# A change to a kernel

A Trainium2 kernel in Tile for eight cores. Each change is traced through the code before it is run; then its result is given, and at the end why.

## The reference

~~~python
import numpy as np
import jax
import jax.numpy as jnp
def _softmax(x, axis=-1):
    return jax.nn.softmax(x, axis=axis)
def _gelu(x):
    return jax.nn.gelu(x, approximate=True)
def _silu(x):
    return jax.nn.silu(x)
def _sigmoid(x):
    return jax.nn.sigmoid(x)
def _layernorm(x, axis=-1, eps=1e-05):
    m = jnp.mean(x, axis=axis, keepdims=True)
    v = jnp.var(x, axis=axis, keepdims=True)
    return (x - m) / jnp.sqrt(v + eps)
def _scatter_add(tgt, idx, src, axis=0):
    return tgt.at[idx].add(src)
def _segment_sum(src, seg, n):
    return jax.ops.segment_sum(src, seg, n)
kernel_name = 'mk_xattn_ffn_d1_seqx_r4_953d0d'
def setup_float32(seed: int=0):
    np.random.seed(seed)
    _w = jnp.asarray
    def _rec_inputs():
        import jax
        import jax.numpy as jnp
        _rk = jax.random.key(0)
        x = 7.22e-05 + 1 * jax.random.normal(jax.random.fold_in(_rk, 1), (16, 256, 256), jnp.float32)
        _lenS = 256 - jax.random.randint(jax.random.fold_in(_rk, 7), (16,), 0, max(1, 256 // 4) + 1, jnp.int32)
        _lenS2 = 256 - jax.random.randint(jax.random.fold_in(_rk, 8), (16,), 0, max(1, 256 // 4) + 1, jnp.int32)
        fside_BxSxS_0 = 4.13588e-05 + 0.999923 * jax.random.normal(jax.random.fold_in(_rk, 11), (16, 256, 256), jnp.float32)
        _ctx_1024P = jax.random.normal(jax.random.fold_in(_rk, 12), (16, 16, 256), jnp.float32)
        _ctx_1024c = jax.random.dirichlet(jax.random.fold_in(_rk, 512), 0.3 * jnp.ones((16,), jnp.float32), (16, 256))
        _ctx_1024t = jnp.einsum('bsk,bkd->bsd', _ctx_1024c, _ctx_1024P)
        _ctx_1024t = _ctx_1024t * jax.lax.rsqrt(jnp.mean(jnp.square(_ctx_1024t)) + 1e-12) * 0.953939
        ctx_1024 = -0.000761806 + 0.999296 * (_ctx_1024t + 0.3 * jax.random.normal(jax.random.fold_in(_rk, 612), (16, 256, 256), jnp.float32))
        return (x, fside_BxSxS_0, ctx_1024)
    x, fside_BxSxS_0, ctx_1024 = _rec_inputs()
    def _L0_xattn_setup():
        import jax, jax.numpy as jnp
        import numpy as np
        DIM = 256
        HEADS = 16
        HEAD_DIM = DIM // HEADS
        B, N1, N2, SLOTS = (8, 256, 256, 64)
        key = jax.random.key(0)
        ks = jax.random.split(key, 12)
        s = 1.0 / np.sqrt(DIM)
        return {'x1': jax.random.normal(ks[0], (B, N1, DIM), dtype=jnp.float32), 'x2': jax.random.normal(ks[1], (B, N2, DIM), dtype=jnp.float32), 'memory_k': jax.random.normal(ks[2], (B, SLOTS, DIM), dtype=jnp.float32), 'memory_v': jax.random.normal(ks[3], (B, SLOTS, DIM), dtype=jnp.float32), 'Wq': jax.random.normal(ks[4], (DIM, DIM), dtype=jnp.float32) * s, 'bq': jnp.zeros((DIM,), dtype=jnp.float32), 'Wk': jax.random.normal(ks[5], (DIM, DIM), dtype=jnp.float32) * s, 'bk': jnp.zeros((DIM,), dtype=jnp.float32), 'Wv': jax.random.normal(ks[6], (DIM, DIM), dtype=jnp.float32) * s, 'bv': jnp.zeros((DIM,), dtype=jnp.float32), 'Wp': jax.random.normal(ks[7], (DIM, DIM), dtype=jnp.float32) * s, 'bp': jnp.zeros((DIM,), dtype=jnp.float32)}
    _L0_xattn_all = _L0_xattn_setup()
    _L0_xattn_in = {k: v for k, v in _L0_xattn_all.items() if k in ('Wq', 'bq', 'Wk', 'bk', 'Wv', 'bv', 'Wp', 'bp')}
    del _L0_xattn_all
    def _L0_ffn_setup():
        import jax, jax.numpy as jnp
        import numpy as np
        B, S, H = (2, 256, 256)
        E, F = (8, 1024)
        GATE_TEMP = 0.1
        key = jax.random.key(0)
        ks = jax.random.split(key, 6)
        s_h = 1.0 / np.sqrt(H)
        s_f = 1.0 / np.sqrt(F)
        return {'hidden_states': jax.random.normal(ks[0], (B, S, H), dtype=jnp.float32), 'w_router': jax.random.normal(ks[1], (H, E), dtype=jnp.float32) * s_h, 'w_gating': jax.random.normal(ks[2], (H, E), dtype=jnp.float32) * s_h, 'w_gate': jax.random.normal(ks[3], (E, H, F), dtype=jnp.float32) * s_h, 'w_up': jax.random.normal(ks[4], (E, H, F), dtype=jnp.float32) * s_h, 'w_down': jax.random.normal(ks[5], (E, F, H), dtype=jnp.float32) * s_f}
    _L0_ffn_all = _L0_ffn_setup()
    _L0_ffn_in = {k: v for k, v in _L0_ffn_all.items() if k in ('w_router', 'w_gating', 'w_gate', 'w_up', 'w_down')}
    del _L0_ffn_all
    return {'x': x, 'fside_BxSxS_0': fside_BxSxS_0, 'ctx_1024': ctx_1024, 'L0_xattn_Wq': _L0_xattn_in['Wq'], 'L0_xattn_bq': _L0_xattn_in['bq'], 'L0_xattn_Wk': _L0_xattn_in['Wk'], 'L0_xattn_bk': _L0_xattn_in['bk'], 'L0_xattn_Wv': _L0_xattn_in['Wv'], 'L0_xattn_bv': _L0_xattn_in['bv'], 'L0_xattn_Wp': _L0_xattn_in['Wp'], 'L0_xattn_bp': _L0_xattn_in['bp'], 'L0_ffn_w_router': _L0_ffn_in['w_router'], 'L0_ffn_w_gating': _L0_ffn_in['w_gating'], 'L0_ffn_w_gate': _L0_ffn_in['w_gate'], 'L0_ffn_w_up': _L0_ffn_in['w_up'], 'L0_ffn_w_down': _L0_ffn_in['w_down']}
def reference_float32(x, fside_BxSxS_0, ctx_1024, L0_xattn_Wq, L0_xattn_bq, L0_xattn_Wk, L0_xattn_bk, L0_xattn_Wv, L0_xattn_bv, L0_xattn_Wp, L0_xattn_bp, L0_ffn_w_router, L0_ffn_w_gating, L0_ffn_w_gate, L0_ffn_w_up, L0_ffn_w_down):
    import jax
    import jax.numpy as jnp
    def _L0_xattn_ref(x1, x2, memory_k, memory_v, Wq, bq, Wk, bk, Wv, bv, Wp, bp):
        import jax, jax.numpy as jnp
        import numpy as np
        DIM = 256
        HEADS = 16
        HEAD_DIM = DIM // HEADS
        B, N1, N2, SLOTS = (8, 256, 256, 64)
        Bn, Nq, C = x1.shape
        H, D = (HEADS, HEAD_DIM)
        scale = D ** (-0.5)
        q = (x1 @ Wq + bq).reshape(Bn, Nq, H, D).transpose(0, 2, 1, 3)
        k = x2 @ Wk + bk
        v = x2 @ Wv + bv
        k = jnp.concatenate([k, memory_k], axis=1)
        v = jnp.concatenate([v, memory_v], axis=1)
        Nkv = k.shape[1]
        k = k.reshape(Bn, Nkv, H, D).transpose(0, 2, 1, 3)
        v = v.reshape(Bn, Nkv, H, D).transpose(0, 2, 1, 3)
        attn = jnp.einsum('bhqd,bhkd->bhqk', q, k) * scale
        attn = jax.nn.softmax(attn, axis=-1)
        out = jnp.einsum('bhqk,bhkd->bhqd', attn, v)
        out = out.transpose(0, 2, 1, 3).reshape(Bn, Nq, C)
        return out @ Wp + bp
    def _L0_ffn_ref(hidden_states, w_router, w_gating, w_gate, w_up, w_down):
        import jax, jax.numpy as jnp
        import numpy as np
        B, S, H = (2, 256, 256)
        E, F = (8, 1024)
        GATE_TEMP = 0.1
        x = hidden_states
        router_probs = jax.nn.softmax(jnp.einsum('bsh,he->bse', x, w_router), axis=-1)
        gate_weights = jax.nn.softmax(jnp.einsum('bsh,he->bse', x, w_gating) / GATE_TEMP, axis=-1)
        g = jnp.einsum('bsh,ehf->ebsf', x, w_gate)
        u = jnp.einsum('bsh,ehf->ebsf', x, w_up)
        h = jax.nn.silu(g) * u
        expert_out = jnp.einsum('ebsf,efh->ebsh', h, w_down)
        cw = router_probs * gate_weights
        cw = cw / (jnp.sum(cw, axis=-1, keepdims=True) + 1e-09)
        out = jnp.einsum('ebsh,bse->bsh', expert_out, cw)
        return out
    x = x + _L0_xattn_ref(_layernorm(x, axis=-1), fside_BxSxS_0, ctx_1024, ctx_1024, L0_xattn_Wq, L0_xattn_bq, L0_xattn_Wk, L0_xattn_bk, L0_xattn_Wv, L0_xattn_bv, L0_xattn_Wp, L0_xattn_bp)
    x = x + _L0_ffn_ref(_layernorm(x, axis=-1), L0_ffn_w_router, L0_ffn_w_gating, L0_ffn_w_gate, L0_ffn_w_up, L0_ffn_w_down)
    return x
_drawn_inputs = setup_float32
def setup_float32(seed=0):
    import zlib
    import numpy as np
    out = dict(_drawn_inputs(seed))
    spreads = {'L0_xattn_bq': (0.0, 0.271),
     'L0_xattn_bk': (0.0, 0.394),
     'L0_xattn_bv': (0.0, 0.1),
     'L0_xattn_bp': (0.0, 0.1)}
    factors = {}
    for name, (base, spread) in spreads.items():
        noise = np.random.default_rng([zlib.crc32(name.encode()), seed]).standard_normal(out[name].shape)
        drawn = base * np.exp(spread * noise) if base else spread * noise
        out[name] = jnp.asarray(drawn.astype(out[name].dtype))
    for name, factor in factors.items():
        out[name] = (out[name] * factor).astype(out[name].dtype)
    return out
def setup_inputs():
    return {k: jnp.asarray(v).astype(jnp.bfloat16) for k, v in setup_float32(0).items()}
def reference(**inputs):
    out = reference_float32(**{k: v.astype(jnp.float32) for k, v in inputs.items()})
    return jax.tree.map(lambda v: v.astype(jnp.bfloat16), out)
~~~

## The kernel

This version passes the check below.

~~~python
import ml_dtypes
import numpy as np
import concourse.bass as bass
from concourse import mybir
BF = mybir.dt.bfloat16
F32 = mybir.dt.float32
ACT = mybir.ActivationFunctionType
ALU = mybir.AluOpType
AX = mybir.AxisListType
ENG = mybir.EngineType
NB = 2
NE = 8
C = 256
FF = 1024
SUM_LO, SUM_HI = 1e-12, 1e12
def input_shard_spec():
    s = (("core_a", "core_b", "hbm"), None, None)
    return {"x": s, "fside_BxSxS_0": s, "ctx_1024": s}
def kernel(tc, ins, outs):
    nc = tc.nc
    x, fs, cx = ins["x"], ins["fside_BxSxS_0"], ins["ctx_1024"]
    out = outs[0]
    const_np = np.eye(128, dtype=np.float32)
    const_dr = nc.inline_tensor(const_np.astype(ml_dtypes.bfloat16), name="const_tab")
    with (
        tc.sbuf_pool(name="const", bufs=1) as cp,
        tc.sbuf_pool(name="wts", bufs=1) as wp,
        tc.sbuf_pool(name="acts", bufs=2) as ap,
        tc.sbuf_pool(name="pt", bufs=2) as ptp,
        tc.sbuf_pool(name="work", bufs=3) as kp,
        tc.sbuf_pool(name="hp", bufs=3) as hp,
        tc.psum_pool(name="ps_gu", bufs=3) as ps_gu,
        tc.psum_pool(name="ps_sc", bufs=4) as ps_sc,
        tc.psum_pool(name="ps_o", bufs=1) as ps_o,
        tc.manual_schedule(engines={ENG.PE, ENG.Activation, ENG.DVE, ENG.Pool}),
    ):
        def bank(shape, dt=F32):
            return ps_gu.tile(shape, dt, name="gu")
        def sbank(shape, dt=F32):
            return ps_sc.tile(shape, dt, name="sc")
        xin, fin, cin = [], [], []
        for b in range(NB):
            xin.append(ap.tile([128, 2, C], BF, name="xin"))
            fin.append(ap.tile([128, 2, C], BF, name="fin"))
            cin.append(ap.tile([128, 2, C], BF, name="cin"))
        const = cp.tile([128, 128], BF, name="const")
        ident = const[:]
        def ldx(eng, dst, src, b):
            eng.dma_start(out=dst[:], in_=src[b].rearrange("(p t) c -> p t c", t=2))
        wraw = {n: cp.tile([128, 2, C], BF, name="raw" + n) for n in ("Wk", "Wq", "Wv")}
        def ldw(eng, n):
            eng.dma_start(out=wraw[n][:], in_=ins["L0_xattn_" + n][:, :].rearrange("(p k) n -> p k n", k=2))
        brow = cp.tile([1, 2, C], BF, name="brow")
        bvB = cp.tile([128, C], BF, name="bvB")
        bpB = cp.tile([128, C], BF, name="bpB")
        wpp = cp.tile([128, 2, C], BF, name="wpp")
        wrt = cp.tile([128, 2, 16], BF, name="wrt")
        wg, wu, wd = [], [], []
        def lde(e):
            g = wp.tile([128, 2, FF], BF, name=f"wg{e}")
            u = wp.tile([128, 2, FF], BF, name=f"wu{e}")
            d = wp.tile([128, 8, C], BF, name=f"wd{e}")
            nc.sync.dma_start(out=g[:], in_=ins["L0_ffn_w_gate"][e].rearrange("(p k) f -> p k f", k=2))
            nc.sync.dma_start(out=u[:], in_=ins["L0_ffn_w_up"][e].rearrange("(p k) f -> p k f", k=2))
            nc.sync.dma_start(out=d[:], in_=ins["L0_ffn_w_down"][e].rearrange("(t p) n -> p t n", p=128))
            wg.append(g); wu.append(u); wd.append(d)
        def zero(eng, t):
            eng.memset(t.bitcast(F32), 0.0)
        one1 = cp.tile([1, 1], BF, name="one1")
        ones = cp.tile([128, 128], BF, name="ones")
        bpad = cp.tile([1, 2, 4, 4, 32], BF, name="bpad")
        mhalf = cp.tile([128, 2], F32, name="mhalf")
        bcol = cp.tile([128, 8], F32, name="bcol")
        wpad = {n: cp.tile([128, 2, 16, 32], BF, name="pad" + n) for n in ("Wk", "Wq")}
        VA = [ap.tile([128, 4, 16, 32], BF, name="va") for _ in range(NB)]
        rsum = cp.tile([128, 4, 4, 4], F32, name="rsum")
        xb = [cp.tile([128, 2, C], F32, name=f"xb{b}") for b in range(NB)]
        nc.gpsimd.dma_start(out=brow[:, 1, :], in_=ins["L0_xattn_bk"][:].unsqueeze(0))
        nc.gpsimd.dma_start(out=brow[:, 0, :], in_=ins["L0_xattn_bq"][:].unsqueeze(0))
        xv = x[0].rearrange("(p t) c -> p t c", t=2)
        nc.sync.dma_start(out=xin[0][:, 0, :], in_=xv[:, 0, :])
        ldx(nc.scalar, fin[0], fs, 0)
        nc.sync.dma_start(out=const[:], in_=const_dr[:, :])
        ldw(nc.scalar, "Wk")
        ldw(nc.sync, "Wq")
        nc.sync.dma_start(out=xin[0][:, 1, :], in_=xv[:, 1, :])
        ldx(nc.sync, cin[0], cx, 0)
        ldw(nc.sync, "Wv")
        nc.sync.dma_start(out=bvB[:], in_=ins["L0_xattn_bv"][:].unsqueeze(0).broadcast_to([128, C]))
        lde(0)
        ldx(nc.sync, xin[1], x, 1)
        ldx(nc.sync, fin[1], fs, 1)
        ldx(nc.sync, cin[1], cx, 1)
        nc.vector.memset(ones[:], 1.0)
        zero(nc.vector, bpad[:])
        nc.vector.memset(bpad[:, 1, :, :, 16:17], 1.0)
        nc.vector.memset(one1[:], 1.0)
        zero(nc.vector, wpad["Wk"][:])
        zero(nc.vector, wpad["Wq"][:])
        zero(nc.gpsimd, VA[0][:, 2:4])
        nc.gpsimd.memset(VA[0][:, 2:4, :, 16:17], 1.0)
        nc.gpsimd.memset(mhalf[:], -0.5)
        def pool_va():
            zero(nc.gpsimd, VA[0][:, 0:2])
            nc.gpsimd.memset(VA[0][:, 0:2, :, 16:17], 1.0)
        def pool_late():
            zero(nc.gpsimd, VA[1][:])
            nc.gpsimd.memset(VA[1][:, :, :, 16:17], 1.0)
            nc.sync.dma_start(out=wpp[:], in_=ins["L0_xattn_Wp"][:, :].rearrange("(i p) n -> p i n", i=2))
            nc.sync.dma_start(out=bpB[:], in_=ins["L0_xattn_bp"][:].unsqueeze(0).broadcast_to([128, C]))
            nc.sync.dma_start(out=wrt[:, :, 0:8], in_=ins["L0_ffn_w_router"][:, :].rearrange("(p k) n -> p k n", k=2))
            nc.sync.dma_start(out=wrt[:, :, 8:16], in_=ins["L0_ffn_w_gating"][:, :].rearrange("(p k) n -> p k n", k=2))
            for e in range(1, NE):
                lde(e)
        late = []
        def run_late():
            while late:
                late.pop(0)()
        def heads(ap2):
            return ap2.rearrange("p (h d) -> p h d", d=16)
        def pr(ap3):
            return ap3.rearrange("p j r -> p (j r)")
        def cp_eng(eng, o, i):
            if eng is nc.scalar:
                eng.copy(o, i)
            else:
                eng.tensor_copy(o, i)
        def bias_a():
            bps = ps_o.tile([128, 8], F32, name="po")
            for i in (1, 0):
                nc.vector.tensor_copy(bpad[:, i, :, :, 0:16], brow[:, i, :].rearrange("p (g j d) -> p g j d", g=4, j=4))
                for g in range(4):
                    nc.tensor.matmul(bps[:, i * 4 + g:i * 4 + g + 1], lhsT=pr(bpad[:, i, g, :, :]),
                                     rhs=one1[:], start=True, stop=True)
            return bps
        def bias_b(bps):
            nc.vector.tensor_copy(bcol[:], bps[:])
        def ln_ops(src, eng=nc.gpsimd):
            st = kp.tile([128, 6], F32, name="ln_st")
            mv = kp.tile([128, 2], F32, name="ln_mv")
            rs = kp.tile([128, 1], F32, name="ln_rs")
            return (mv, rs), [
                lambda: nc.vector.bn_stats(st[:], src()),
                lambda: nc.vector.bn_aggr(mv[:], st[:]),
                lambda: eng.tensor_scalar(rs[:], mv[:, 1:2], 1e-5, None, op0=ALU.add),
                lambda: nc.gpsimd.tensor_tensor(rs[:], rs[:], mhalf[:, 0:1], op=ALU.pow),
            ]
        def ln_a(src):
            st, ops = ln_ops(lambda: src, nc.vector)
            for fn in ops:
                fn()
            return st
        def ln_b(eng, dst, src, mv, rs):
            eng.tensor_scalar(dst, src, mv[:, 0:1], rs[:], op0=ALU.subtract, op1=ALU.mult)
        def tr_in(src, tp):
            for k in range(2):
                nc.tensor.transpose(tp[:, k, :], src.rearrange("p (c k) -> p k c", k=2)[:, k, :], ident)
        QT, KT = {}, {}
        class Prep:
            def __init__(self, b):
                self.b = b
                QT[b] = ap.tile([128, 4, 256], BF, name="qt")
                KT[b] = ap.tile([128, 4, 512], BF, name="kt")
                self.fT = ap.tile([128, 2, 256], BF, name="fT")
                self.x1 = ap.tile([128, 2, C], BF, name="x1")
                self.xT = ap.tile([128, 2, 256], BF, name="x1T")
                self.st = {}
                self.pm = bank
            def f_t(self, eng):
                tp = self.pm([128, 2, 2, 128], BF)
                for t in range(2):
                    tr_in(fin[self.b][:, t, :], tp[:, t])
                for k in range(2):
                    cp_eng(eng, self.fT[:, k, :].rearrange("p (t q) -> p t q", t=2), tp[:, :, k, :])
            def ln1(self, t):
                self.st[t] = ln_a(xin[self.b][:, t, :])
            def ln1_ops(self, t):
                self.st[t], ops = ln_ops(lambda: xin[self.b][:, t, :])
                return ops
            def ln2(self, t, eng):
                ln_b(eng, self.x1[:, t, :], xin[self.b][:, t, :], *self.st[t])
            def x_t(self, t, eng):
                tp = self.pm([128, 2, 128], BF)
                tr_in(self.x1[:, t, :], tp)
                cp_eng(eng, self.xT[:, :, t * 128:(t + 1) * 128], tp[:])
            def ctx_v(self, eng):
                for t in range(2):
                    cp_eng(eng, VA[self.b][:, 2 + t, :, 0:16], heads(cin[self.b][:, t, :]))
            def ctx_k(self, gp, n, eng):
                tp = self.pm([128, n, 2, 128], BF)
                for i in range(n):
                    for t in range(2):
                        nc.tensor.transpose(tp[:, i, t, :], pr(VA[self.b][:, 2 + t, 4 * (gp + i):4 * (gp + i) + 4, :]), ident)
                cp_eng(eng, KT[self.b][:, gp:gp + n, 256:512], tp[:].rearrange("p g t q -> p g (t q)"))
            def k(self, g, eng):
                p = self.pm([128, 256])
                for k in range(2):
                    nc.tensor.matmul(p[:], lhsT=pr(wpad["Wk"][:, k, 4 * g:4 * g + 4, :]), rhs=self.fT[:, k, :],
                                     start=(k == 0), stop=(k == 1))
                if eng is nc.scalar:
                    eng.activation(KT[self.b][:, g, 0:256], p[:], ACT.Identity, bias=bcol[:, 4 + g:5 + g])
                else:
                    eng.tensor_scalar(KT[self.b][:, g, 0:256], p[:], bcol[:, 4 + g:5 + g], None, op0=ALU.add)
            def q(self, t, g0, n):
                p = self.pm([128, n, 128])
                for i in range(n):
                    for k in range(2):
                        nc.tensor.matmul(p[:, i, :], lhsT=pr(wpad["Wq"][:, k, 4 * (g0 + i):4 * (g0 + i) + 4, :]),
                                         rhs=self.xT[:, k, t * 128:(t + 1) * 128], start=(k == 0), stop=(k == 1))
                nc.vector.tensor_tensor(QT[self.b][:, g0:g0 + n, t * 128:(t + 1) * 128], p[:],
                                        bcol[:, g0:g0 + n].unsqueeze(2).broadcast_to([128, n, 128]), op=ALU.add)
            def v(self, t):
                pv = self.pm([128, C])
                for k in range(2):
                    nc.tensor.matmul(pv[:], lhsT=self.fT[:, k, t * 128:(t + 1) * 128], rhs=wraw["Wv"][:, k, :],
                                     start=(k == 0), stop=(k == 1))
                nc.vector.tensor_tensor(VA[self.b][:, t, :, 0:16], heads(pv[:]), heads(bvB[:]), op=ALU.add)
        class Unit:
            def __init__(self, b, t):
                self.b, self.t, self.u = b, t, 2 * b + t
                self.ts = slice(t * 128, (t + 1) * 128)
                self.pt, self.s = {}, {}
                self.on = None
                self.pm = sbank
            def scores(self, g, js=(0, 1, 2, 3)):
                qt, kt = QT[self.b], KT[self.b]
                if g not in self.pt:
                    self.pt[g] = ptp.tile([128, 4, 4, 128], BF, name="pt")
                for j in js:
                    self.s[j] = sbank([128, 512])
                for kk in range(4):
                    for j in js:
                        r = slice(32 * j, 32 * j + 32)
                        nc.tensor.matmul(self.s[j][:, kk * 128:(kk + 1) * 128], lhsT=kt[r, g, kk * 128:(kk + 1) * 128],
                                         rhs=qt[r, g, self.ts], start=True, stop=True)
            def exp(self, g, j):
                nc.scalar.activation(self.pt[g][:, j, :, :].rearrange("p k q -> p (k q)"), self.s[j][:], ACT.Exp, scale=0.25)
            def maxsub(self, g):
                qt, kt = QT[self.b], KT[self.b]
                mx = kp.tile([128, 4, 32], BF, name="rc")
                nc.vector.memset(mx[:], 0.0)
                for j in range(4):
                    r = slice(32 * j, 32 * j + 32)
                    s = sbank([128, 512])
                    nc.tensor.matmul(s[:], lhsT=qt[r, g, self.ts], rhs=kt[r, g, :], start=True, stop=True)
                    nc.vector.tensor_reduce(mx[:, j, 16:17], s[:], axis=AX.X, op=ALU.max, negate=True)
                mt = self.pm([128, 128])
                nc.tensor.matmul(mt[:], lhsT=pr(mx[:]), rhs=ident, start=True, stop=True)
                nc.vector.tensor_tensor(qt[:, g, self.ts], qt[:, g, self.ts], mt[:], op=ALU.add)
            def pv(self, g):
                po = self.pm([128, 4, 32])
                for j in range(4):
                    for kk in range(4):
                        nc.tensor.matmul(po[:, j, 0:17], lhsT=self.pt[g][:, j, kk, :],
                                         rhs=VA[self.b][:, kk, 4 * g + j, 0:17], start=(kk == 0), stop=(kk == 3))
                def fin():
                    if self.on is None:
                        self.on = ap.tile([128, 16, 16], BF, name="on")
                        self.onT = ap.tile([128, 2, 128], BF, name="onT")
                    rc = rsum[:, self.u, g, :]
                    nc.vector.reciprocal(rc, po[:, :, 16])
                    nc.vector.tensor_tensor(self.on[:, 4 * g:4 * g + 4, :], po[:, :, 0:16],
                                            rc.unsqueeze(2).broadcast_to([128, 4, 16]), op=ALU.mult)
                late.append(fin)
            def tr(self, i):
                tp = self.pm([128, 128], BF)
                nc.tensor.transpose(tp[:], self.on[:, 8 * i:8 * i + 8, :].rearrange("p h d -> p (h d)"), ident)
                late.append(lambda: nc.vector.tensor_copy(self.onT[:, i, :], tp[:]))
            def oproj(self, ks=(0, 1)):
                if ks[0] == 0:
                    self.pp = self.pm([128, C])
                pp = self.pp
                for k in ks:
                    nc.tensor.matmul(pp[:], lhsT=self.onT[:, k, :], rhs=wpp[:, k, :], start=(k == 0), stop=(k == 1))
                if ks[-1] != 1:
                    return
                def fin():
                    self.xr = hp.tile([128, C], F32, name="xr")
                    nc.vector.tensor_tensor(self.xr[:], pp[:], xb[self.b][:, self.t, :], op=ALU.add)
                late.append(fin)
            def ln2_ops(self, eng=nc.gpsimd):
                self.st, ops = ln_ops(lambda: self.xr[:], eng)
                return ops
            def ln2(self):
                self.x2 = kp.tile([128, C], BF, name="x2")
                ln_b(nc.vector, self.x2[:], self.xr[:], *self.st)
            def x2t(self):
                tp = self.pm([128, 2, 128], BF)
                tr_in(self.x2[:], tp)
                def fin():
                    self.xnT = hp.tile([128, 2, 128], BF, name="xnT")
                    nc.vector.tensor_copy(self.xnT[:], tp[:])
                late.append(fin)
            def router1(self):
                lg = self.pm([128, 16])
                for k in range(2):
                    nc.tensor.matmul(lg[:], lhsT=self.xnT[:, k, :], rhs=wrt[:, k, :], start=(k == 0), stop=(k == 1))
                def fin():
                    self.l4 = kp.tile([128, 2, 8], F32, name="l4")
                    self.m4 = kp.tile([128, 2], F32, name="m4")
                    self.lgv = lg[:].rearrange("p (r e) -> p r e", r=2)
                    nc.vector.tensor_reduce(self.m4[:], self.lgv, axis=AX.X, op=ALU.max)
                late.append(fin)
            def router_sub(self):
                nc.vector.tensor_tensor(self.l4[:], self.lgv, self.m4[:].unsqueeze(2).broadcast_to([128, 2, 8]), op=ALU.subtract)
            def router_exp(self):
                nc.scalar.activation(self.l4[:, 0, :], self.l4[:, 0, :], ACT.Exp)
                nc.scalar.activation(self.l4[:, 1, :], self.l4[:, 1, :], ACT.Exp, scale=10.0)
            def router2(self, half):
                self.cw = hp.tile([128, 8], F32, name="cw")
                l4, cw = self.l4, self.cw
                s4 = kp.tile([128, 2], F32, name="s4")
                s2 = kp.tile([128, 1], F32, name="s2")
                v = nc.vector
                return [
                    lambda: v.tensor_reduce(s4[:], l4[:], axis=AX.X, op=ALU.add),
                    lambda: v.reciprocal(s4[:], s4[:]),
                    lambda: v.tensor_tensor(l4[:], l4[:], s4[:].unsqueeze(2).broadcast_to([128, 2, 8]), op=ALU.mult),
                    lambda: v.tensor_tensor(cw[:], l4[:, 0, :], l4[:, 1, :], op=ALU.mult),
                    lambda: v.tensor_reduce(s2[:], cw[:], axis=AX.X, op=ALU.add),
                    lambda: v.tensor_scalar(s2[:], s2[:], 1e-9, None, op0=ALU.add),
                    lambda: v.reciprocal(s2[:], s2[:]),
                    lambda: v.tensor_scalar(cw[:], cw[:], s2[:], 0.5 if half else 1.0, op0=ALU.mult, op1=ALU.mult),
                ]
            def router2_all(self, half):
                for fn in self.router2(half):
                    fn()
        def gu(un, e, f):
            if f == 0:
                un.h = getattr(un, "h", {})
                un.h[e] = hp.tile([128, 8, 128], BF, name="h")
            pg = bank([128, 2, 256])
            for i, w in enumerate((wg[e], wu[e])):
                for ff in range(2):
                    for k in range(2):
                        nc.tensor.matmul(pg[:, i, ff * 128:(ff + 1) * 128],
                                         lhsT=w[:, k, (f + ff) * 128:(f + ff + 1) * 128], rhs=un.xnT[:, k, :],
                                         start=(k == 0), stop=(k == 1))
            return pg
        def act(un, e, f, pg, mode):
            hv = un.h[e][:, f:f + 2, :].rearrange("p f q -> p (f q)")
            if mode == "S":
                sg = kp.tile([128, 256], BF, name="sg")
                nc.scalar.activation(sg[:], pg[:, 0, :], ACT.Silu)
                nc.vector.tensor_tensor(hv, sg[:], pg[:, 1, :], op=ALU.mult)
                return
            th = kp.tile([128, 256], F32, name="th")
            tg = kp.tile([128, 256], BF, name="tg")
            nc.scalar.activation(th[:], pg[:, 0, :], ACT.Tanh, scale=0.5)
            if mode == "P":
                us = kp.tile([128, 256], BF, name="us")
                nc.scalar.copy(us[:], pg[:, 1, :])
            nc.vector.scalar_tensor_tensor(tg[:], in0=th[:], scalar=1.0, in1=pg[:, 0, :], op0=ALU.add, op1=ALU.mult)
            if mode == "P":
                nc.gpsimd.tensor_tensor(hv, tg[:], us[:], op=ALU.mult)
            else:
                nc.vector.tensor_tensor(hv, tg[:], pg[:, 1, :], op=ALU.mult)
        def down(un, e, f):
            if f == 0:
                un.po = sbank([128, C]) if un is u3 and e == NE - 1 else ps_o.tile([128, C], F32, name="po")
            for i in (f, f + 1):
                nc.tensor.matmul(un.po[:], lhsT=un.h[e][:, i, :], rhs=wd[e][:, i, :], start=(i == 0), stop=(i == 7))
            if f == 6:
                po = un.po
                def fin():
                    if e == NE - 1:
                        un.fo = hp.tile([128, C], BF, name="fo")
                    dst = un.fo[:] if e == NE - 1 else un.xr[:]
                    nc.vector.scalar_tensor_tensor(dst, in0=po[:], scalar=un.cw[:, e:e + 1], in1=un.xr[:],
                                                   op0=ALU.mult, op1=ALU.add)
                    if e == NE - 1:
                        un.send()
                late.append(fin)
        class Send:
            def __init__(self, src, shape, name):
                self.every = ap.tile([128, 8] + shape, BF, name=name)
                self.cm = tc.collective(replica_groups=[list(range(8))], shared_outs=[self.every[:]], sems=1)
                self.cc = self.cm.__enter__()
                self.cc.remote_dma_broadcast_einops(self.every[:], src[:], remote_sem=self.cc.sems[0], repeat="R p f -> S p R f")
            def recv(self):
                self.cc.wait_inc(self.cc.sems[0], 16, acquire=[self.every[:]])
                self.cm.__exit__(None, None, None)
                return self.every
        ov = out[:, :, :].rearrange("(r b) (p t) c -> b t p r c", b=2, t=2)
        def store(un):
            every = un.snd.recv()
            nc.sync.dma_start(out=ov[un.b, un.t], in_=every[:])
        def check_a():
            ok = kp.tile([128, 64], F32, name="okt")
            okb = kp.tile([128, 4], BF, name="okb")
            okr = kp.tile([128, 1], F32, name="okr")
            sv = rsum[:].rearrange("p u g j -> p (u g j)")
            v = nc.vector
            return okb, [
                lambda: v.tensor_scalar(ok[:], sv, SUM_LO, None, op0=ALU.is_ge),
                lambda: v.scalar_tensor_tensor(ok[:], in0=sv, scalar=SUM_HI, in1=ok[:], op0=ALU.is_le, op1=ALU.mult),
                lambda: v.tensor_reduce(okr[:], ok[:], axis=AX.X, op=ALU.min),
                lambda: v.tensor_copy(okb[:], okr[:].broadcast_to([128, 4])),
            ]
        def check_b(okb):
            cnt = sbank([128, 4])
            nc.tensor.matmul(cnt[:], lhsT=ones[:], rhs=okb[:], start=True, stop=True)
            return cnt
        def check_c(cnt):
            bad = kp.tile([128, 4], BF, name="badt")
            nc.vector.tensor_scalar(bad[:], cnt[:], 127.5, None, op0=ALU.is_lt)
            return Send(bad, [4], "okev")
        def check_d(snd):
            every = snd.recv()
            okr = kp.tile([1, 1], F32, name="okr1")
            flag = cp.tile([1, 1], mybir.dt.int32, name="flag")
            nc.vector.tensor_reduce(okr[:], every[0:1, :, 0], axis=AX.X, op=ALU.max)
            late.append(lambda: nc.vector.tensor_copy(flag[:], okr[:]))
            return flag
        p0, p1 = Prep(0), Prep(1)
        u0, u1, u2, u3 = units = [Unit(0, 0), Unit(0, 1), Unit(1, 0), Unit(1, 1)]
        u0.pm = u1.pm = bank
        def pad_w(n, eng):
            for k in range(2):
                eng.tensor_copy(wpad[n][:, k, :, 0:16], heads(wraw[n][:, k, :]))
        def warm(n, pool=None):
            wt = (pool or bank)([128, 128])
            for _ in range(n):
                nc.tensor.matmul(wt[:], lhsT=ones[:], rhs=ones[:], start=True, stop=True)
        def sc(un, g, i):
            un.scores(g, (2 * i, 2 * i + 1))
            un.exp(g, 2 * i)
            un.exp(g, 2 * i + 1)
        def xbias(b):
            for t in range(2):
                nc.gpsimd.tensor_tensor(xb[b][:, t, :], xin[b][:, t, :], bpB[:], op=ALU.add)
        warm(25, sbank)
        p0.ln1(0)
        p0.f_t(nc.scalar)
        bps = bias_a()
        warm(4, sbank)
        p0.ln2(0, nc.vector)
        pad_w("Wk", nc.vector)
        pad_w("Wq", nc.gpsimd)
        p0.ctx_v(nc.vector)
        bias_b(bps)
        p0.x_t(0, nc.vector)
        p0.k(0, nc.scalar)
        p0.ctx_k(0, 1, nc.scalar)
        p0.q(0, 0, 2)
        p0.ln1(1)
        pool_va()
        pool_late()
        sc(u0, 0, 0)
        sc(u0, 0, 1)
        p0.ctx_k(1, 1, nc.vector)
        p0.k(1, nc.vector)
        p0.ln2(1, nc.vector)
        p0.v(0)
        sc(u0, 1, 0)
        p0.v(1)
        p0.q(0, 2, 2)
        sc(u0, 1, 1)
        p0.k(2, nc.vector)
        p0.ctx_k(2, 2, nc.vector)
        u0.pv(0); run_late()
        sc(u0, 2, 0)
        p0.k(3, nc.vector)
        sc(u0, 2, 1)
        u0.pv(1); run_late()
        xbias(0)
        p1.ctx_v(nc.gpsimd)
        xbias(1)
        p0.x_t(1, nc.vector)
        sc(u0, 3, 0)
        p1.f_t(nc.vector)
        u0.tr(0); run_late()
        p0.q(1, 0, 2)
        sc(u0, 3, 1)
        u0.pv(2); run_late()
        p1.k(0, nc.vector)
        ln10, ln11 = p1.ln1_ops(0), p1.ln1_ops(1)
        ln10[0]()
        warm(4)
        u0.pv(3); run_late()
        ln11[0]()
        sc(u1, 0, 0)
        sc(u1, 0, 1)
        u0.oproj((0,))
        u0.tr(1); run_late()
        for fn in ln10[1:] + ln11[1:]:
            fn()
        warm(4)
        u0.oproj((1,)); run_late()
        for fn in u0.ln2_ops(nc.vector):
            fn()
        sc(u1, 1, 0)
        warm(6)
        u1.pv(0); run_late()
        sc(u1, 1, 1)
        u0.ln2()
        p0.q(1, 2, 2)
        warm(3)
        u0.x2t(); run_late()
        p1.ln2(0, nc.vector)
        p1.ln2(1, nc.vector)
        p1.v(0)
        slots, early = {}, {}
        def at(i, fn):
            slots.setdefault(i, []).append(fn)
        def group_slots(un, g, i):
            at(i, lambda: un.scores(g))
            for j in range(4):
                at(i + 1 + j, lambda j=j: un.exp(g, j))
            at(i + 5, lambda: un.pv(g))
            if g % 2:
                early.setdefault(i + 7, []).append(lambda: un.tr(g // 2))
                at(i + 7, run_late)
        def post_slots(un, i, half):
            ops, r2 = [], {}
            def el(j, fn):
                early.setdefault(j, []).append(fn)
            at(i, un.oproj)
            at(i + 1, lambda: ops.extend(un.ln2_ops()))
            at(i + 1, lambda: ops[0]())
            at(i + 1, lambda: late.append(ops[1]))
            at(i + 2, lambda: ops[2]())
            at(i + 2, lambda: ops[3]())
            at(i + 3, un.ln2)
            el(i + 6, un.x2t)
            at(i + 6, run_late)
            el(i + 8, un.router1)
            at(i + 8, run_late)
            at(i + 8, lambda: late.append(un.router_sub))
            at(i + 9, un.router_exp)
            at(i + 10, lambda: r2.update(ops=un.router2(half)))
            for k in range(8):
                at(i + 10 + k // 2, lambda k=k: (late.append if k % 2 else (lambda f: f()))(r2["ops"][k]))
        u0.pm = u1.pm = p1.pm = sbank
        at(0, lambda: u0.router1())
        at(1, lambda: u0.router_sub())
        at(2, lambda: u0.router_exp())
        at(2, lambda: u1.pv(1))
        r20 = {}
        at(3, lambda: r20.update(ops=u0.router2(True)))
        for k in range(8):
            at(3 + k // 2, lambda k=k: (late.append if k % 2 and k < 7 else (lambda f: f()))(r20["ops"][k]))
        at(3, lambda: u1.tr(0))
        for i, fn in ((11, lambda: p1.ctx_k(0, 2, nc.scalar)),
                      (12, lambda: p1.x_t(0, nc.scalar)), (16, lambda: p1.q(0, 0, 4)),
                      (18, lambda: p1.v(1)), (20, lambda: p1.k(1, nc.vector)), (26, lambda: p1.k(2, nc.vector)), (19, lambda: p1.x_t(1, nc.scalar)),
                      (27, lambda: p1.ctx_k(2, 2, nc.vector)), (34, lambda: p1.k(3, nc.vector)), (36, lambda: p1.q(1, 0, 4))):
            at(i, fn)
        group_slots(u1, 2, 5)
        group_slots(u1, 3, 13)
        post_slots(u1, 21, True)
        for g in range(4):
            group_slots(u2, g, 22 + 8 * g)
        post_slots(u2, 54, True)
        for g in range(4):
            group_slots(u3, g, 56 + 8 * g)
        post_slots(u3, 88, False)
        chk = {}
        at(100, lambda: chk.update(zip(("ok", "ops"), check_a())))
        for k in range(4):
            at(100 + k, lambda k=k: chk["ops"][k]())
        at(110, lambda: chk.update(cnt=check_b(chk["ok"])))
        at(110, lambda: late.append(lambda: chk.update(snd=check_c(chk["cnt"]))))
        at(119, lambda: chk.update(flag=check_d(chk["snd"])))
        at(123, lambda: chk.update(bad=nc.values_load(chk["flag"][:], min_val=0, max_val=1)))
        for c in range(3):
            def send(c=c):
                units[c].snd = Send(units[c].fo, [C], "every")
            units[c].send = send
            if c < 2:
                at(32 * (c + 1) + 16, lambda c=c: store(units[c]))
        at(96 + 13, lambda: store(u2))
        def send3():
            u3.snd = Send(u3.fo, [C], "every")
            store(u3)
        u3.send = send3
        NS = 32 * 4
        PD = (3, 5)
        pgs = {}
        def where(i):
            c, s = divmod(i, 32)
            return units[c], s // 4, 2 * (s % 4)
        def apass(i):
            mode = "S" if i >= 96 else ("P" if i % 8 not in PD else "D")
            act(*where(i), pgs.pop(i), mode)
        def downs(i):
            if i >= 4 and i % 4 != 3:
                down(*where(i - 4))
                if i % 4 == 2:
                    down(*where(i - 3))
        for i in range(NS):
            pgs[i] = gu(*where(i))
            if i == NS - 1:
                downs(i - 1)
            run_late()
            if i > 0:
                apass(i - 1)
            for fn in early.get(i, ()):
                fn()
            if i < NS - 2:
                downs(i)
            for fn in slots.get(i, ()):
                fn()
        for i in range(NS - 4, NS - 1):
            down(*where(i))
        apass(NS - 1)
        run_late()
        down(*where(NS - 1))
        run_late()
        with tc.If(chk["bad"] > 0):
            for bt in ((0, 0), (0, 1), (1, 0), (1, 1)):
                un = Unit(*bt)
                for g in range(4):
                    un.maxsub(g)
                    un.scores(g)
                    for j in range(4):
                        un.exp(g, j)
                    un.pv(g); run_late()
                un.tr(0); un.tr(1); run_late()
                un.oproj(); run_late()
                for fn in un.ln2_ops():
                    fn()
                un.ln2()
                un.x2t(); run_late()
                un.router1(); run_late()
                un.router_sub()
                un.router_exp()
                un.router2_all(True)
                def send(un=un):
                    un.snd = Send(un.fo, [C], "every")
                    store(un)
                un.send = send
                for e in range(NE):
                    for f in range(0, 8, 2):
                        act(un, e, f, gu(un, e, f), "D")
                    for f in range(0, 8, 2):
                        down(un, e, f)
                    run_late()
~~~

## The check

Each version is built for the chip and then run in the instruction-level simulator with its race detector on. The run must end, and the outputs must be finite and agree with the reference within bounds. A version can fail by a data race, a semaphore race, a deadlock, NaN or inf, wrong values, a read of memory that it has not written, or a refusal by the build. The simulator fills memory that was never written with NaN and refuses most reads of bytes that still belong to an earlier tile. Tile gives a tile its slot at its first write; tiles of one tag take their slots in the order in which the code first writes them, while other ready work may be reordered; a deadlock over slots is found when the kernel is built. The race detector takes semaphore waits and drains, with what follows from them, as order. Queue order serves between TensorE's matmuls and transposes, except in the row-tile case below; on another engine it does not order a compute instruction's write after an earlier compute instruction's read, whatever the distance. It also counts as data races, when nothing orders them, two engines on one PSUM bank and 32-partition quadrant, reads included; two matmuls from different row tiles of one tiling mode into one bank and quadrant; and two Pool instructions in which different Q7 cores both read or both write the same 16 partitions, the cores being counted from each operand's start partition. A wait on an engine's compute instruction covers its earlier compute instructions. Most reads of SBUF or PSUM bytes last written under another tensor's name are refused, padding included.

## Change 1, to the kernel above

~~~diff
--- before.py
+++ after.py
@@ -581,7 +581,7 @@
             c, s = divmod(i, 32)
             return units[c], s // 4, 2 * (s % 4)
         def apass(i):
-            mode = "S" if i >= 96 else ("P" if i % 8 not in PD else "D")
+            mode = "S" if i >= 100 else ("P" if i % 8 not in PD else "D")
             act(*where(i), pgs.pop(i), mode)
         def downs(i):
             if i >= 4 and i % 4 != 3:
~~~

### Trace

1. The diff has one hunk with one line. In `apass`, the threshold for mode "S" moves from 96 to 100. Only i = 96, 97, 98 and 99 change mode. The buffers touched are the work-pool tags `sg`, `th`, `tg` and `us` (three slots each), the `h` tile of those steps and the PSUM tile `pg`. No semaphore, shape or index expression is written differently.

2. Which work is this? `where(i)` does `divmod(i, 32)`. For i = 96 it gives c = 3, s = 0, so u3, expert 0, f = 0. For 97, 98 and 99 it gives u3, expert 0 and f = 2, 4, 6. For i = 100 it gives s = 4, expert 1. The four moved steps are exactly expert 0 of u3, covering all eight f blocks.
 Modes: 96 % 8 = 0, 97 % 8 = 1 and 98 % 8 = 2 are not in `PD = (3, 5)`, so they are "P". 99 % 8 = 3 gives "D". Steps 100 to 127 stay "S", and 0 to 95 are unchanged.

3. Are operands and memories legal? In "P", ScalarE copies `pg[:, 1, :]` to `us` in SBUF, and Pool executes `nc.gpsimd.tensor_tensor(hv, tg[:], us[:], op=ALU.mult)`. All three operands are SBUF, so Pool does not meet PSUM. In "D" and in the `scalar_tensor_tensor`, VectorE takes `th` or `tg` from SBUF and one PSUM input, within the limit of one PSUM tensor input. This closes on those operands.

4. Can slots deadlock or data be read before it is written? `th` is written by Tanh, then read by VectorE. `tg` is written whole (256 columns) before the multiply. `us` is written by the scalar copy before Pool reads it. Each tile's last reader follows in the same `act` call, so the three-slot rotation releases normally. `sg` merely starts four trips later.
 For `h`, i = 96 to 99 write blocks 0 to 7 of `un.h[0]`: six through Pool and two through VectorE. `downs` at i = 100 calls `down(*where(96))`, at 101 `where(97)`, and at 102 `where(98)` and `where(99)`. `apass(99)` runs in trip 100, ahead of the last read at 102. No read of an unwritten block appears.

5. Is anything on Pool or ScalarE now crossing? `post_slots(u3, 88, False)` puts Pool's `ln2_ops` at 89 and 90, and `router_exp` at 97. Those write `ln_rs` and `l4`, tiles apart from `tg`, `us` and `h`. Pool work on `hv` goes to distinct columns, and each Pool operand starts at partition 0, so each core keeps its own 16 partitions. ScalarE alternates Tanh with Exp; the Trainium skill places both in `exp_and_others`, and table loads are inserted by the compiler. Nothing here fails.

6. Does the arithmetic agree? "S" gives silu(g)·u. The tanh branch gives `th` = tanh(g/2), then `(th + 1.0) * pg[:, 0, :]`. Since silu(g) = g(1 + tanh(g/2))/2, `tg` is 2·silu(g), and `hv` is 2·silu(g)·u. Where is the factor one half?

7. It sits in `router2`: the last op multiplies `cw` by `0.5 if half else 1.0`. For u0, `u0.router2(True)`; u1 and u2 get `True` in `post_slots`. For u3 the call is `post_slots(u3, 88, False)`, so `cw` carries 1.0 for all eight experts. `down`'s `fin` applies `scalar=un.cw[:, e:e + 1]` with no per-expert correction. Expert 0 of u3 is therefore added twice over, with experts 1 to 7 right.

8. How large is it? The excess is cw0·expert_out0 on u3's 128 tokens of each core. The gating softmax divides its logits by 0.1, so weights are near one-hot, and expert 0 dominates on about one token in eight of that unit. There g and u have about unit spread, silu(g)·u has rms near 0.6, and `w_down` with scale 1/32 over 1024 terms keeps 0.6. The output itself has rms a little above 1. So some 1/32 of all rows move by about half their size, giving roughly 8 to 9 percent relative error over the whole output. The bounds are not printed, but bf16 rounding is far below this.

9. Could the fallback rescue it? It runs only if `chk["bad"] > 0`, which tests the reciprocals of the softmax sums in `rsum`, not expert values. These inputs passed on the main path with nothing altered there, and `bad` has no link to the mode.

10. Weighing: slots, ordering and legality show no fault. The doubled expert 0 of u3 is certain on every schedule and stays finite. The forecast is wrong values, the remaining doubt being the unprinted tolerance.

Verdict before the run: it gives wrong values (chance of passing: 4 in 100).

### Result

The version gave wrong values.

~~~text
AssertionError: relative error 6.807926e-02 > 2e-2
assert 0.06807925866519639 < 0.02
~~~

## Trying a fix

Step 7 found this fault: `post_slots(u3, 88, False)` leaves 1.0 in all of u3's `cw`, while tiles 96 to 99 now deliver twice silu(g)·u for expert 0. The message's relative error 6.807926e-02 against 2e-2 is that doubled expert; the repair must halve only column 0 of that `cw`.

~~~diff
--- before.py
+++ after.py
@@ -556,4 +556,5 @@
             group_slots(u3, g, 56 + 8 * g)
         post_slots(u3, 88, False)
+        at(102, lambda: nc.vector.tensor_scalar(u3.cw[:, 0:1], u3.cw[:, 0:1], 0.5, None, op0=ALU.mult))
         chk = {}
         at(100, lambda: chk.update(zip(("ok", "ops"), check_a())))
~~~

The last `router2` op of u3 is queued in slot 101 and runs in trip 102's first `run_late`. The new op follows in slot 102, and expert 0's `fin` reads column 0 in trip 103. Columns 1 to 7 keep 1.0 for the Silu tiles. It adds one in-place VectorE op on an existing tile, with no slot or PSUM use, and the failed run reached the comparison. Little risk remains. Chance of passing: 95 in 100.

The patched version passed the check.

The pass confirms that halving column 0 in slot 102, between the last `router2` op and expert 0's `fin`, cures the fault, though the patched version was not run on a chip. The change is kept whole, at the price of one more VectorE op. The try's "leaves 1.0 in all of u3's `cw`" is false: 1.0 is the factor, and `cw` holds normalised weights, as do columns 1 to 7.

## Why change 1 failed

The deciding rule is arithmetic in the code: the activation form and the `cw` factor must agree for each unit and expert. Before the change the threshold 96 made every u3 expert "S", which matched the factor 1.0. A chip would compute the same doubled term, as the code settles; not run there.

The trace in hindsight. The forecast was right. Steps 6 and 7 decided it.

Step 5 is false in "Pool's `ln2_ops` at 89 and 90": slot 89 issues `ops[0]`, `bn_stats` on VectorE, and `ops[1]`, `bn_aggr`, is VectorE too; only `ops[2]` and `ops[3]`, at 90, are Pool's.

Step 8 is false in "roughly 8 to 9 percent": the run gave 6.8. Its estimate rested on guessed spreads and near one-hot weights.

Step 9's "passed on the main path" was an inference, since no flag value is printed. The result bears it out: the fallback uses "D" with `router2_all(True)`, which agree, so running it would have replaced the wrong u3.

The tolerance left open is 2e-2.

To carry over. When a change moves steps between an activation form that carries a factor of two and one that does not, list the affected unit and expert indices and check that the combine weight for exactly those indices carries the matching half.
